# Adjacency symmetrisation reworked: one job form per row and column group, diagonal groups included, with a longer mirror lag

A Trainium2 kernel in raw Bass, reviewed for correctness before it was run.

## The reference

~~~python
import numpy as np
import jax
import jax.numpy as jnp
def _softmax(x, axis=-1):
    return jax.nn.softmax(x, axis=axis)
def _gelu(x):
    return jax.nn.gelu(x, approximate=True)
def _silu(x):
    return jax.nn.silu(x)
def _sigmoid(x):
    return jax.nn.sigmoid(x)
def _layernorm(x, axis=-1, eps=1e-05):
    m = jnp.mean(x, axis=axis, keepdims=True)
    v = jnp.var(x, axis=axis, keepdims=True)
    return (x - m) / jnp.sqrt(v + eps)
def _scatter_add(tgt, idx, src, axis=0):
    return tgt.at[idx].add(src)
def _segment_sum(src, seg, n):
    return jax.ops.segment_sum(src, seg, n)
kernel_name = 'mk_adj_preln_d1_adj_r2_3937d6'
def setup_inputs(seed: int=0):
    np.random.seed(seed)
    _w = jnp.asarray
    def _rec_inputs():
        import jax
        import jax.numpy as jnp
        _gk = jax.random.key(seed)
        x = 7.22e-05 + 1 * jax.random.normal(jax.random.fold_in(_gk, 1), (8, 2048, 128), jnp.float32)
        _a = jax.random.bernoulli(jax.random.fold_in(_gk, 2), 0.000976562, (2048, 2048))
        _a = jnp.logical_or(_a, jnp.swapaxes(_a, -1, -2))
        _a = jnp.logical_or(_a, jnp.eye(2048, dtype=bool))
        _af = _a.astype(jnp.float32)
        _af = _af * jax.random.uniform(jax.random.fold_in(_gk, 3), (2048, 2048), jnp.float32, 0.05, 0.119748)
        adj = _af
        return (x, adj)
    x, adj = _rec_inputs()
    def _L0_gnn_setup():
        import jax, jax.numpy as jnp
        import numpy as np
        B, N, F_IN, F_OUT = (8, 2048, 128, 128)
        key = jax.random.key(seed)
        k1, k2, k3 = jax.random.split(key, 3)
        H = jax.random.normal(k1, (B, N, F_IN), dtype=jnp.float32)
        W = jax.random.normal(k2, (F_IN, F_OUT), dtype=jnp.float32) * (1.0 / np.sqrt(F_IN))
        A = jax.random.normal(k3, (N, N), dtype=jnp.float32) * (1.414 * np.sqrt(2.0 / (N + N)))
        return {'H': H, 'W': W, 'A': A}
    _L0_gnn_all = _L0_gnn_setup()
    _L0_gnn_in = {k: v for k, v in _L0_gnn_all.items() if k in ('W',)}
    del _L0_gnn_all
    return {'x': x, 'adj': adj, 'L0_gnn_W': _L0_gnn_in['W']}
def reference(x, adj, L0_gnn_W):
    import jax
    import jax.numpy as jnp
    def _L0_gnn_ref(H, W, A):
        import jax, jax.numpy as jnp
        import numpy as np
        B, N, F_IN, F_OUT = (8, 2048, 128, 128)
        HW = jnp.einsum('bnf,fo->bno', H, W)
        A_norm = jax.nn.relu((A + A.T) * 0.5)
        D = jnp.sum(A_norm, axis=1)
        D_safe = jnp.where(D > 0, D, 1.0)
        d_inv_sqrt = jnp.where(D > 0, D_safe ** (-0.5), 0.0)
        DAD = d_inv_sqrt[:, None] * A_norm * d_inv_sqrt[None, :]
        L_norm = jnp.eye(N, dtype=H.dtype) - DAD
        out = jnp.einsum('nm,bmo->bno', L_norm, HW)
        return jax.nn.relu(out)
    h = jnp.maximum(_layernorm(x, axis=-1), 0.0)
    x = x + _L0_gnn_ref(h, L0_gnn_W, adj)
    return x
_drawn_inputs = setup_inputs
def setup_inputs(seed=0):
    import zlib
    import numpy as np
    out = dict(_drawn_inputs(seed))
    spreads = {}
    factors = {}
    for name, (base, spread) in spreads.items():
        noise = np.random.default_rng([zlib.crc32(name.encode()), seed]).standard_normal(out[name].shape)
        drawn = base * np.exp(spread * noise) if base else spread * noise
        out[name] = jnp.asarray(drawn.astype(out[name].dtype))
    for name, factor in factors.items():
        out[name] = (out[name] * factor).astype(out[name].dtype)
    return out
~~~

## The kernel before

This version passed the check below.

~~~python
from contextlib import ExitStack
import concourse.bass as bass
from concourse import mybir
from concourse.alu_op_type import AluOpType as ALU
F32 = mybir.dt.float32
F16 = mybir.dt.float16
U32 = mybir.dt.uint32
ACT = mybir.ActivationFunctionType
AX_X = mybir.AxisListType.X
P = 128
GRP = 4
WIDE = GRP * P
EPS = 1e-5
L_SCALE = 2.0 ** 14
H_SCALE = 2.0 ** 10
X_EARLY_SLOTS = (0, 1, 2, 2, 4, 5, 6, 7)
X_EARLY = len(X_EARLY_SLOTS)
MIRROR_LAG = 2
X_RING = 3
LN_SLOTS = 6
STATS_LEAD = 3
LN_OPS = 7
TMP_SLOTS = 2
LEAD = 3
def gnn_layer(nc, x, adj, w, out):
    B, N, F = x.shape
    T = N // P
    G = T // GRP
    HALVES = B // GRP
    STEPS = G * T
    assert (HALVES, F, w.shape[1]) == (2, P, P)
    jobs, jobs_of_row = [], []
    for n in range(T):
        first = len(jobs)
        if n % GRP == GRP - 1:
            jobs += [("diag", n // GRP, 0), ("diag", n // GRP, 1)]
        jobs += [("pair", n, g) for g in range(n // GRP)]
        jobs_of_row.append(range(first, len(jobs)))
    sums_in_job = [1 if kind == "pair" else 2 for kind, _, _ in jobs]
    sums_to = [sum(sums_in_job[:j + 1]) for j in range(len(jobs))]
    pairs = [j for j, job in enumerate(jobs) if job[0] == "pair"]
    pair_no = {j: q for q, j in enumerate(pairs)}
    plan = []
    for row in jobs_of_row:
        steps, pending = [], []
        for j in row:
            steps.append(("job", j))
            if j in pair_no:
                pending.append(j)
            if len(pending) > MIRROR_LAG:
                steps.append(("mirror", pending.pop(0)))
        plan.append(steps + [("x", None)] + [("mirror", j) for j in pending])
    x_slot = list(X_EARLY_SLOTS)
    x_slot += [T + i for i in range(T - X_EARLY)]
    x_slot += [2 * T + (STEPS - T) * i // T for i in range(T)]
    drow_slot = [T] + [T + T * g - LEAD - 2 for g in range(1, G)]
    assert max(x_slot) + 2 < T + STEPS
    x_at = {}
    for u, slot in enumerate(x_slot):
        x_at.setdefault(slot, []).append(u)
    turned = []
    for slot in range(T + STEPS):
        turned += [("drow", g) for g in range(G) if drow_slot[g] == slot] + [("x", u) for u in x_at.get(slot, [])]
    turn_no = {job: i for i, job in enumerate(turned)}
    x_v = x.rearrange("(h b) (t p) f -> h t p b f", b=GRP, p=P)
    out_v = out.rearrange("(h b) (t p) f -> h t p b f", b=GRP, p=P)
    adj_v = adj.rearrange("(t p) m -> t p m", p=P)
    with ExitStack() as ctx:
        def sb(name, shape, dt=F32):
            return ctx.enter_context(nc.sbuf_tensor(name, shape, dt))
        def sem(name):
            return ctx.enter_context(nc.semaphore(name))
        S = sb("S", [P, T, N])
        L16 = S[:].bitcast(F16)
        hw_hi = sb("hw_hi", [P, HALVES, T, WIDE], F16)
        hw_lo = sb("hw_lo", [P, HALVES, T, WIDE], F16)
        x_ring = sb("x_ring", [P, X_RING, WIDE])
        hT = sb("hT", [P, 2, WIDE])
        tmp = sb("tmp", [P, TMP_SLOTS, WIDE])
        drow = sb("drow", [P, WIDE])
        sums = sb("sums", [P, GRP, WIDE])
        res = sb("res", [P, 2, WIDE])
        ident = sb("ident", [P, P])
        w_sb = sb("w_sb", [P, P])
        svec = sb("svec", [P, P])
        stats = sb("stats", [P, 2, GRP, 6])
        mv = sb("mv", [P, LN_SLOTS, GRP, 2])
        lnt = sb("lnt", [P, 2, 4, GRP])
        mhalf = sb("mhalf", [P, GRP])
        deg_part = sb("deg_part", [P, T, G])
        deg = sb("deg", [P, 6, T])
        dcol = sb("dcol", [P, T])
        ndcol = sb("ndcol", [P, T])
        ones, w_abs, w_raw, w_inv = (res[:, 0, i * P:(i + 1) * P] for i in range(4))
        w_sum = res[:, 1, 0:P]
        ones_col = sb("ones_col", [P, 1])
        ps = ctx.enter_context(nc.psum_tensor("ps", [P, 8, WIDE], F32))
        def hw_bank(u):
            return ps[:, 6 if u < X_EARLY else 6 + (u - X_EARLY) % 2, :]
        early = [half16[:, 1].rearrange("p t w -> p (t w)").bitcast(F32) for half16 in (hw_hi, hw_lo)]
        def x_buf(u, b0=0, b1=GRP):
            if u < T:
                k = u % (T // 2)
                return early[u // (T // 2)][:, k * WIDE + b0 * P:k * WIDE + b1 * P]
            return x_ring[:, (u - T) % X_RING, b0 * P:b1 * P]
        adj_in = [sem(f"adj_in{n}") for n in range(T)]
        w_in = sem("w_in")
        x_early_in = [sem(f"x_early_in{u}") for u in range(T)]
        x_ring_in = [sem(f"x_ring_in{s}") for s in range(X_RING)]
        sums_in = [sem(f"sums_in{s}") for s in range(GRP)]
        out_done = [sem(f"out_done{s}") for s in range(GRP)]
        ident_zero = sem("ident_zero")
        ident_ready = sem("ident_ready")
        w_chain = sem("w_chain")
        w_summed = sem("w_summed")
        a_turned = sem("a_turned")
        a_added = sem("a_added")
        s_ready = sem("s_ready")
        m_turned = sem("m_turned")
        m_taken = sem("m_taken")
        zeroed = sem("zeroed")
        deg_chain = sem("deg_chain")
        deg_safe = sem("deg_safe")
        deg_root = sem("deg_root")
        d_ready = sem("d_ready")
        stats_raw = sem("stats_raw")
        stats_ready = sem("stats_ready")
        ln_chain = sem("ln_chain")
        xn_ready = sem("xn_ready")
        xn_dve = sem("xn_dve")
        t_turned = sem("t_turned")
        t_taken = sem("t_taken")
        hw_done = sem("hw_done")
        hw_hi_ready = sem("hw_hi_ready")
        hw_lo_ready = sem("hw_lo_ready")
        l_diag = sem("l_diag")
        l_scaled = sem("l_scaled")
        l_hi_ready = sem("l_hi_ready")
        l_lo_ready = sem("l_lo_ready")
        prod_done = sem("prod_done")
        prod_taken = sem("prod_taken")
        sum_ready = sem("sum_ready")
        def load_x(queue, u):
            done = x_early_in[u] if u < T else x_ring_in[(u - T) % X_RING]
            queue.dma_start(x_buf(u).rearrange("p (b f) -> p b f", b=GRP), x_v[u // T, u % T]).then_inc(done, 16)
        block = ctx.enter_context(nc.Block())
        @block.sync
        def _(sp):
            load_x(sp, 0)
            sp.dma_start(w_raw, w).then_inc(w_in, 16)
            for u in range(1, X_EARLY):
                load_x(sp, u)
            for n in range(T):
                sp.dma_start(S[:, n, :], adj_v[n]).then_inc(adj_in[n], 16)
            for u in range(X_EARLY, T + X_RING):
                load_x(sp, u)
            for half in range(HALVES):
                for g in range(G):
                    first = GRP * (half * G + g)
                    for nb in range(GRP):
                        if first:
                            sp.wait_ge(out_done[nb], 4 * first)
                        sp.dma_start(sums[:, nb, :].rearrange("p (b f) -> p b f", b=GRP),
                                     x_v[half, GRP * g + nb]).then_inc(sums_in[nb], 16)
                    for nb in range(GRP):
                        sp.wait_ge(sum_ready, first + nb + 1)
                        sp.dma_start(out_v[half, GRP * g + nb],
                                     sums[:, nb, :].rearrange("p (b f) -> p b f", b=GRP)).then_inc(out_done[nb], 16)
            for nb in range(GRP):
                sp.wait_ge(out_done[nb], 16 * HALVES * G)
        @block.gpsimd
        def _(pool):
            nc.gpsimd.memset(ident[:], 0.0).then_inc(ident_zero, 1)
            nc.gpsimd.memset(mhalf[:], -0.5).then_inc(ident_zero, 1)
            pool.wait_ge(ident_zero, 2)
            nc.gpsimd.affine_select(out=ident[:], in_=ident[:], compare_op=ALU.not_equal, fill=1.0, base=0,
                                    pattern=[[-1, P]], channel_multiplier=1).then_inc(ident_ready, 1)
            for u in range(HALVES * T):
                neg_mean, v, y, t = (lnt[:, u % 2, i, :] for i in range(4))
                at = LN_OPS * u
                pool.wait_ge(stats_ready, u + 1)
                if 2 <= u < X_EARLY + 2:
                    pool.wait_ge(xn_dve, u - 1)
                nc.gpsimd.tensor_scalar(v, mv[:, u % LN_SLOTS, :, 1], 1.0, EPS, ALU.mult, ALU.add).then_inc(ln_chain, 1)
                nc.gpsimd.tensor_scalar(neg_mean, mv[:, u % LN_SLOTS, :, 0], -1.0, 0.0, ALU.mult,
                                        ALU.add).then_inc(ln_chain, 1)
                pool.wait_ge(ln_chain, at + 1)
                nc.gpsimd.tensor_tensor(y, v, mhalf[:], ALU.pow).then_inc(ln_chain, 1)
                pool.wait_ge(ln_chain, at + 3)
                nc.gpsimd.tensor_tensor(t, v, y, ALU.mult).then_inc(ln_chain, 1)
                pool.wait_ge(ln_chain, at + 4)
                nc.gpsimd.tensor_tensor(t, t, y, ALU.mult).then_inc(ln_chain, 1)
                pool.wait_ge(ln_chain, at + 5)
                nc.gpsimd.tensor_scalar(t, t, -0.5, 1.5, ALU.mult, ALU.add).then_inc(ln_chain, 1)
                pool.wait_ge(ln_chain, at + 6)
                nc.gpsimd.tensor_tensor(y, y, t, ALU.mult).then_inc(ln_chain, 1)
                pool.wait_ge(ln_chain, at + 7)
                for b in range(GRP // 2 if u < X_EARLY else 0, GRP):
                    xs = x_buf(u, b, b + 1)
                    last = nc.gpsimd.tensor_scalar(xs, xs, neg_mean[:, b:b + 1], y[:, b:b + 1], ALU.add, ALU.mult)
                last.then_inc(xn_ready, 1)
        @block.scalar
        def _(act):
            def take_hT(u):
                act.wait_ge(t_turned, turn_no[("x", u)] + 1)
                if u >= 2:
                    act.wait_ge(hw_done, u - 1)
                nc.scalar.activation(hT[:, u % 2, :], ps[:, 4 + turn_no[("x", u)] % 2, :],
                                     ACT.Relu).then_inc(t_taken, 1)
                if T <= u < HALVES * T - X_RING:
                    load_x(act, u + X_RING)
            def take_drow(g):
                act.wait_ge(t_turned, turn_no[("drow", g)] + 1)
                if g:
                    act.wait_ge(l_scaled, T * g)
                nc.scalar.activation(drow[:], ps[:, 4 + turn_no[("drow", g)] % 2, :], ACT.Copy).then_inc(t_taken, 1)
            def split_hw_hi(u):
                act.wait_ge(hw_done, u + 1)
                nc.scalar.activation(hw_hi[:, u // T, u % T, :], hw_bank(u),
                                     ACT.Copy).then_inc(hw_hi_ready, 1)
            def split_l_hi(t):
                g, mt = t // T, t % T
                act.wait_ge(l_scaled, t + 1)
                nc.scalar.activation(L16[:, mt, 2 * g * WIDE:(2 * g + 1) * WIDE], tmp[:, t % TMP_SLOTS, :],
                                     ACT.Copy).then_inc(l_hi_ready, 1)
            def x_work(slot):
                for u in x_at.get(slot - 1, []):
                    split_hw_hi(u)
                for u in x_at.get(slot, []):
                    take_hT(u)
            act.wait_ge(ident_ready, 1)
            nc.scalar.activation(deg[:, 5, 0:1], ident[:, 0:1], ACT.Sqrt)
            def relu_s(j):
                kind, a, b = jobs[j]
                for i in range(sums_in_job[j]):
                    mt, g = (a, b) if kind == "pair" else (GRP * a + 2 * b + i, a)
                    act.wait_ge(a_added, sums_to[j] - sums_in_job[j] + i + 1)
                    piece = S[:, mt, g * WIDE:(g + 1) * WIDE]
                    nc.scalar.activation(piece, piece, ACT.Relu,
                                         accum_out=deg_part[:, mt, g:g + 1]).then_inc(s_ready, 1)
            def take_mirror(j):
                _, n, g = jobs[j]
                q = pair_no[j]
                act.wait_ge(m_turned, q + 1)
                nc.scalar.activation(S[:, GRP * g:GRP * (g + 1), n * P:(n + 1) * P],
                                     ps[:, 2 * (j % 2) + 1, :].rearrange("p (k c) -> p k c", k=GRP),
                                     ACT.Copy).then_inc(m_taken, 1)
            act.wait_ge(zeroed, 1)
            for slot in range(T):
                for what, j in plan[slot]:
                    if what == "job":
                        relu_s(j)
                    elif what == "mirror":
                        take_mirror(j)
                    else:
                        x_work(slot)
            act.wait_ge(deg_safe, 1)
            nc.scalar.activation(deg[:, 3, :], deg[:, 2, :], ACT.Sqrt).then_inc(deg_root, 1)
            for tau in range(STEPS):
                if tau == 0:
                    take_drow(0)
                    for t in range(LEAD):
                        split_l_hi(t)
                if tau + LEAD < STEPS:
                    split_l_hi(tau + LEAD)
                for g in range(1, G):
                    if drow_slot[g] == T + tau:
                        take_drow(g)
                x_work(T + tau)
        @block.vector
        def _(dve):
            def statistics(u):
                if u < T:
                    dve.wait_ge(x_early_in[u], 16)
                else:
                    dve.wait_ge(x_ring_in[(u - T) % X_RING], 16 * ((u - T) // X_RING + 1))
                if u >= LN_SLOTS:
                    dve.wait_ge(xn_ready, u - LN_SLOTS + 1)
                for b in range(GRP):
                    nc.vector.bn_stats(stats[:, u % 2, b, :], x_buf(u, b, b + 1)).then_inc(stats_raw, 1)
                for b in range(GRP):
                    dve.wait_ge(stats_raw, GRP * u + b + 1)
                    last = nc.vector.bn_aggr(mv[:, u % LN_SLOTS, b, :], stats[:, u % 2, b, :])
                last.then_inc(stats_ready, 1)
            def normalise(u):
                dve.wait_ge(ln_chain, LN_OPS * (u + 1))
                for b in range(GRP // 2):
                    xs = x_buf(u, b, b + 1)
                    last = nc.vector.tensor_scalar(xs, xs, lnt[:, u % 2, 0, b:b + 1], lnt[:, u % 2, 2, b:b + 1],
                                                   ALU.add, ALU.mult)
                last.then_inc(xn_dve, 1)
            def split_hw_lo(u):
                dve.wait_ge(hw_hi_ready, u + 1)
                nc.vector.tensor_tensor(hw_lo[:, u // T, u % T, :], hw_bank(u),
                                        hw_hi[:, u // T, u % T, :], ALU.subtract).then_inc(hw_lo_ready, 1)
            def x_work(slot):
                for u in x_at.get(slot - 2, []):
                    if u >= X_EARLY:
                        split_hw_lo(u)
                for u in x_at.get(slot + 1, []):
                    if u < X_EARLY:
                        normalise(u)
                for u in x_at.get(slot + STATS_LEAD, []):
                    statistics(u)
                for u in x_at.get(slot - 1, []):
                    if u < X_EARLY:
                        split_hw_lo(u)
            def add_transposed(j):
                kind, a, b = jobs[j]
                bank = 2 * (j % 2)
                dve.wait_ge(a_turned, j + 1 if kind == "pair" else j + 2 - b)
                for i in range(sums_in_job[j]):
                    mt, g = (a, b) if kind == "pair" else (GRP * a + 2 * b + i, a)
                    piece = S[:, mt, g * WIDE:(g + 1) * WIDE]
                    nc.vector.tensor_tensor(piece, ps[:, bank + i, :], piece, ALU.add).then_inc(a_added, 1)
            def scale_l(t):
                g, mt = t // T, t % T
                buf = tmp[:, t % TMP_SLOTS, :]
                if mt == 0:
                    dve.wait_ge(t_taken, turn_no[("drow", g)] + 1)
                if t >= TMP_SLOTS:
                    dve.wait_ge(l_lo_ready, t - TMP_SLOTS + 1)
                ins = nc.vector.scalar_tensor_tensor(buf, S[:, mt, g * WIDE:(g + 1) * WIDE], ndcol[:, mt:mt + 1],
                                                     drow[:], ALU.mult, ALU.mult)
                if mt // GRP == g:
                    ins.then_inc(l_diag, 1)
                    dve.wait_ge(l_diag, mt + 1)
                    d = buf[:, (mt % GRP) * P:(mt % GRP + 1) * P]
                    ins = nc.vector.scalar_tensor_tensor(d, ident[:], L_SCALE, d, ALU.mult, ALU.add)
                ins.then_inc(l_scaled, 1)
            def split_l_lo(t):
                g, mt = t // T, t % T
                dve.wait_ge(l_hi_ready, t + 1)
                nc.vector.tensor_tensor(L16[:, mt, (2 * g + 1) * WIDE:(2 * g + 2) * WIDE], tmp[:, t % TMP_SLOTS, :],
                                        L16[:, mt, 2 * g * WIDE:(2 * g + 1) * WIDE],
                                        ALU.subtract).then_inc(l_lo_ready, 1)
            def take_product(e):
                dve.wait_ge(prod_done, e + 1)
                if e >= 2:
                    dve.wait_ge(sum_ready, e - 1)
                nc.vector.scalar_tensor_tensor(
                    res[:, e % 2, :].rearrange("p (b f) -> p b f", b=GRP),
                    ps[:, e % GRP, :].rearrange("p (b f) -> p b f", b=GRP), 0.0,
                    svec[:].unsqueeze(1).to_broadcast([P, GRP, P]), ALU.max, ALU.mult).then_inc(prod_taken, 1)
            def add_x(e):
                dve.wait_ge(prod_taken, e + 1)
                dve.wait_ge(sums_in[e % GRP], 16 * (e // GRP + 1))
                nc.vector.tensor_tensor(sums[:, e % GRP, :], res[:, e % 2, :], sums[:, e % GRP, :],
                                        ALU.add).then_inc(sum_ready, 1)
            def finish_group(first):
                take_product(first)
                for nb in range(1, GRP):
                    take_product(first + nb)
                    add_x(first + nb - 1)
                add_x(first + GRP - 1)
            nc.vector.memset(ones, 1.0).then_inc(w_chain, 1)
            nc.vector.memset(ones_col[:], 1.0)
            nc.vector.memset(deg_part[:], 0.0).then_inc(zeroed, 1)
            dve.wait_ge(w_in, 16)
            nc.vector.scalar_tensor_tensor(w_abs, w_raw, -1.0, w_raw, ALU.mult, ALU.max).then_inc(w_chain, 1)
            for slot in range(STATS_LEAD):
                for u in x_at.get(slot, []):
                    statistics(u)
            for u in x_at.get(0, []):
                normalise(u)
            dve.wait_ge(w_summed, 1)
            nc.vector.tensor_scalar(w_sum, ps[:, 6, 0:P], 1e-30, None, ALU.max).then_inc(w_chain, 1)
            dve.wait_ge(w_chain, 3)
            nc.vector.tensor_scalar(w_sum.bitcast(U32), w_sum.bitcast(U32), 0x7F800000, None,
                                    ALU.bitwise_and).then_inc(w_chain, 1)
            dve.wait_ge(w_chain, 4)
            nc.vector.reciprocal(w_inv, w_sum).then_inc(w_chain, 1)
            nc.vector.tensor_scalar(svec[:], w_sum, 1.0 / (L_SCALE * H_SCALE), None, ALU.mult)
            dve.wait_ge(w_chain, 5)
            nc.vector.scalar_tensor_tensor(w_sb[:], w_raw, H_SCALE, w_inv, ALU.mult, ALU.mult).then_inc(w_chain, 1)
            for slot in range(T):
                for what, j in plan[slot]:
                    if what == "job":
                        add_transposed(j)
                    elif what == "x":
                        x_work(slot)
            D, none, safe, root, y, t = (deg[:, i, :] for i in range(6))
            dve.wait_ge(s_ready, sums_to[-1])
            nc.vector.reduce_sum(D, deg_part[:], AX_X).then_inc(deg_chain, 1)
            dve.wait_ge(deg_chain, 1)
            dve.wait_ge(m_turned, len(pairs))
            nc.vector.tensor_tensor(D[:, 0:T - GRP], ps[:, 7, 0:T - GRP], D[:, 0:T - GRP],
                                    ALU.add).then_inc(deg_chain, 1)
            dve.wait_ge(deg_chain, 2)
            dve.wait_ge(m_taken, len(pairs))
            nc.vector.tensor_scalar(none, D, 0.0, None, ALU.is_le).then_inc(deg_chain, 1)
            dve.wait_ge(deg_chain, 3)
            nc.vector.tensor_tensor(safe, D, none, ALU.add).then_inc(deg_safe, 1)
            dve.wait_ge(deg_root, 1)
            nc.vector.reciprocal(y, root).then_inc(deg_chain, 1)
            dve.wait_ge(deg_chain, 4)
            nc.vector.tensor_tensor(t, safe, y, ALU.mult).then_inc(deg_chain, 1)
            dve.wait_ge(deg_chain, 5)
            nc.vector.tensor_tensor(t, t, y, ALU.mult).then_inc(deg_chain, 1)
            dve.wait_ge(deg_chain, 6)
            nc.vector.tensor_scalar(t, t, -0.5, 1.5, ALU.mult, ALU.add).then_inc(deg_chain, 1)
            nc.vector.tensor_scalar(none, D, 0.0, None, ALU.is_gt).then_inc(deg_chain, 1)
            dve.wait_ge(deg_chain, 7)
            nc.vector.tensor_tensor(y, y, t, ALU.mult).then_inc(deg_chain, 1)
            dve.wait_ge(deg_chain, 9)
            nc.vector.tensor_tensor(dcol[:], y, none, ALU.mult).then_inc(d_ready, 1)
            nc.vector.scalar_tensor_tensor(ndcol[:], y, -L_SCALE, none, ALU.mult, ALU.mult).then_inc(deg_chain, 1)
            dve.wait_ge(deg_chain, 10)
            for tau in range(STEPS):
                if tau == 0:
                    scale_l(0)
                    for t in range(LEAD):
                        scale_l(t + 1)
                        split_l_lo(t)
                elif tau % T == 0:
                    finish_group(GRP * (tau // T - 1))
                if tau + LEAD + 1 < STEPS:
                    scale_l(tau + LEAD + 1)
                if tau + LEAD < STEPS:
                    split_l_lo(tau + LEAD)
                x_work(T + tau)
            for first in range(GRP * (G - 1), GRP * G * HALVES, GRP):
                finish_group(first)
        @block.tensor
        def _(pe):
            pe.wait_ge(w_chain, 2)
            nc.tensor.matmul(ps[:, 6, 0:P], ones, w_abs, start=True, stop=True).then_inc(w_summed, 1)
            pe.wait_ge(ident_ready, 1)
            def turn_adj(j):
                kind, a, b = jobs[j]
                bank = 2 * (j % 2)
                if j >= 2:
                    pe.wait_ge(a_added, sums_to[j - 2])
                if kind == "pair":
                    for i in range(GRP):
                        last = nc.tensor.transpose(ps[:, bank, i * P:(i + 1) * P],
                                                   S[:, GRP * b + i, a * P:(a + 1) * P], ident[:])
                else:
                    before = sum(1 for p in pairs if p < j)
                    if before:
                        pe.wait_ge(m_taken, before)
                    for i in range(2):
                        r = GRP * a + 2 * b + i
                        for k in range(GRP):
                            last = nc.tensor.transpose(ps[:, bank + i, k * P:(k + 1) * P],
                                                       S[:, GRP * a + k, r * P:(r + 1) * P], ident[:])
                last.then_inc(a_turned, 1)
            def turn_mirror(j):
                _, n, g = jobs[j]
                q = pair_no[j]
                pe.wait_ge(s_ready, sums_to[j])
                if q >= 2:
                    pe.wait_ge(m_taken, q - 1)
                for i in range(GRP):
                    block = S[:, n, (GRP * g + i) * P:(GRP * g + i + 1) * P]
                    nc.tensor.transpose(ps[:, 2 * (j % 2) + 1, i * P:(i + 1) * P], block, ident[:])
                    last = nc.tensor.matmul(ps[:, 7, GRP * g + i:GRP * g + i + 1], block, ones_col[:],
                                            start=(q == 0 and i == 0), stop=(j == pairs[-1] and i == GRP - 1),
                                            skip_group_check=True)
                last.then_inc(m_turned, 1)
            def turn(job):
                i = turn_no[job]
                if i >= 2:
                    pe.wait_ge(t_taken, i - 1)
                for k in range(GRP):
                    if job[0] == "x":
                        src = x_buf(job[1], k, k + 1)
                    else:
                        src = dcol[:, GRP * job[1] + k:GRP * job[1] + k + 1].to_broadcast([P, P])
                    last = nc.tensor.transpose(ps[:, 4 + i % 2, k * P:(k + 1) * P], src, ident[:])
                last.then_inc(t_turned, 1)
            def multiply_w(u):
                pe.wait_ge(t_taken, turn_no[("x", u)] + 1)
                if u == 0:
                    pe.wait_ge(w_chain, 6)
                if u:
                    pe.wait_ge(hw_lo_ready, u if u <= X_EARLY else u - 1)
                for b in range(GRP):
                    last = nc.tensor.matmul(hw_bank(u)[:, b * P:(b + 1) * P], hT[:, u % 2, b * P:(b + 1) * P],
                                            w_sb[:], start=True, stop=True)
                last.then_inc(hw_done, 1)
            def x_work(slot):
                for u in x_at.get(slot - 1, []):
                    multiply_w(u)
                for u in x_at.get(slot, []):
                    pe.wait_ge(xn_ready, u + 1)
                    if u < X_EARLY:
                        pe.wait_ge(xn_dve, u + 1)
                    turn(("x", u))
            rows_in = 0
            for slot in range(T):
                if jobs_of_row[slot]:
                    for n in range(rows_in, slot + 1):
                        pe.wait_ge(adj_in[n], 16)
                    rows_in = slot + 1
                for what, j in plan[slot]:
                    if what == "job":
                        turn_adj(j)
                    elif what == "mirror":
                        turn_mirror(j)
                    else:
                        x_work(slot)
            def products(g, half, mt, taken, blocks=range(GRP)):
                for nb in blocks:
                    if mt == 0 and taken is not None:
                        pe.wait_ge(prod_taken, taken + nb + 1)
                    acc = ps[:, nb, :]
                    hi, lo = (L16[:, mt, bass.ds(g * (2 * WIDE) + part * WIDE + nb * P, P)] for part in (0, 1))
                    nc.tensor.matmul(acc, hi, hw_hi[:, half, mt, :], start=(mt == 0), stop=False)
                    nc.tensor.matmul(acc, hi, hw_lo[:, half, mt, :], start=False, stop=False)
                    last = nc.tensor.matmul(acc, lo, hw_hi[:, half, mt, :], start=False, stop=(mt == T - 1))
                    if mt == T - 1:
                        last.then_inc(prod_done, 1)
            for tau in range(STEPS):
                g, mt = tau // T, tau % T
                for gg in range(G):
                    if drow_slot[gg] == T + tau:
                        if gg == 0:
                            pe.wait_ge(d_ready, 1)
                        turn(("drow", gg))
                x_work(T + tau)
                pe.wait_ge(l_lo_ready, tau + 1)
                if g == 0:
                    pe.wait_ge(hw_lo_ready, mt + 1)
                products(g, 0, mt, GRP * (g - 1) if g else None)
            pe.wait_ge(hw_lo_ready, HALVES * T)
            with pe.Fori(0, G) as g:
                for nb in range(GRP):
                    for mt in range(T):
                        products(g, 1, mt, g * GRP + GRP * (G - 1), [nb])
_INS = ["x", "adj", "L0_gnn_W"]
def kernel(**inputs):
    import numpy as _np
    import concourse.bacc as _bacc
    from concourse import mybir as _mybir
    from concourse.bass_utils import run_bass_kernel_spmd as _run
    nc = _bacc.Bacc("TRN2", target_bir_lowering=False, num_devices=1, dynamic_dma_scratch_size=1024)
    arrays, args = {}, []
    for name in _INS:
        a = _np.ascontiguousarray(inputs[name])
        arrays[f"in_{name}_dram"] = a
        args.append(nc.dram_tensor(f"in_{name}_dram", a.shape, _mybir.dt.from_np(a.dtype), kind="ExternalInput").ap())
    x = arrays["in_x_dram"]
    out = nc.dram_tensor("out_0_dram", x.shape, _mybir.dt.from_np(x.dtype), kind="ExternalOutput").ap()
    gnn_layer(nc, *args, out)
    r = _run(nc, [arrays], core_ids=[0])
    return r.results[0]["out_0_dram"]
~~~

## The change

The change lets symmetrisation of the adjacency's diagonal groups start as soon as each row of tiles arrives, instead of waiting for a whole group of four rows. Every row `n` now handles only its lower triangle, in jobs `(n, g, k)` where the diagonal group takes `k = n % GRP + 1` blocks. The upper blocks, those inside a diagonal group included, are produced by transposing the finished lower blocks. Mirrors run three jobs behind, alternate between two PSUM banks by mirror number, and also feed the column sums that complete the degrees.

~~~diff
--- before.py
+++ after.py
@@ -14,9 +14,9 @@
 L_SCALE = 2.0 ** 14
 H_SCALE = 2.0 ** 10
 X_EARLY_SLOTS = (0, 1, 2, 2, 4, 5, 6, 7)
 X_EARLY = len(X_EARLY_SLOTS)
-MIRROR_LAG = 2
+MIRROR_LAG = 3
 X_RING = 3
 LN_SLOTS = 6
 STATS_LEAD = 3
 LN_OPS = 7
@@ -28,29 +28,22 @@
     G = T // GRP
     HALVES = B // GRP
     STEPS = G * T
     assert (HALVES, F, w.shape[1]) == (2, P, P)
-    jobs, jobs_of_row = [], []
-    for n in range(T):
-        first = len(jobs)
-        if n % GRP == GRP - 1:
-            jobs += [("diag", n // GRP, 0), ("diag", n // GRP, 1)]
-        jobs += [("pair", n, g) for g in range(n // GRP)]
-        jobs_of_row.append(range(first, len(jobs)))
-    sums_in_job = [1 if kind == "pair" else 2 for kind, _, _ in jobs]
-    sums_to = [sum(sums_in_job[:j + 1]) for j in range(len(jobs))]
-    pairs = [j for j, job in enumerate(jobs) if job[0] == "pair"]
-    pair_no = {j: q for q, j in enumerate(pairs)}
-    plan = []
-    for row in jobs_of_row:
-        steps, pending = [], []
-        for j in row:
-            steps.append(("job", j))
-            if j in pair_no:
-                pending.append(j)
-            if len(pending) > MIRROR_LAG:
-                steps.append(("mirror", pending.pop(0)))
-        plan.append(steps + [("x", None)] + [("mirror", j) for j in pending])
+    jobs = [(n, g, GRP if g < n // GRP else n % GRP + 1) for n in range(T) for g in range(n // GRP + 1)]
+    mirrors = [j for j, (n, g, k) in enumerate(jobs) if n != GRP * g]
+    mirror_no = {j: q for q, j in enumerate(mirrors)}
+    mirror_blocks = [k - (n // GRP == g) for n, g, k in jobs]
+    plan, pending = [[] for _ in range(T)], []
+    for j, (n, g, _) in enumerate(jobs):
+        plan[n].append(("job", j))
+        if j in mirror_no:
+            pending.append(j)
+        if len(pending) > MIRROR_LAG:
+            plan[n].append(("mirror", pending.pop(0)))
+        if g == n // GRP:
+            plan[n].append(("x", None))
+    plan[T - 1] += [("mirror", j) for j in pending]
     x_slot = list(X_EARLY_SLOTS)
     x_slot += [T + i for i in range(T - X_EARLY)]
     x_slot += [2 * T + (STEPS - T) * i // T for i in range(T)]
     drow_slot = [T] + [T + T * g - LEAD - 2 for g in range(1, G)]
@@ -230,21 +223,18 @@
                     take_hT(u)
             act.wait_ge(ident_ready, 1)
             nc.scalar.activation(deg[:, 5, 0:1], ident[:, 0:1], ACT.Sqrt)
             def relu_s(j):
-                kind, a, b = jobs[j]
-                for i in range(sums_in_job[j]):
-                    mt, g = (a, b) if kind == "pair" else (GRP * a + 2 * b + i, a)
-                    act.wait_ge(a_added, sums_to[j] - sums_in_job[j] + i + 1)
-                    piece = S[:, mt, g * WIDE:(g + 1) * WIDE]
-                    nc.scalar.activation(piece, piece, ACT.Relu,
-                                         accum_out=deg_part[:, mt, g:g + 1]).then_inc(s_ready, 1)
+                n, g, k = jobs[j]
+                act.wait_ge(a_added, j + 1)
+                piece = S[:, n, g * WIDE:g * WIDE + k * P]
+                nc.scalar.activation(piece, piece, ACT.Relu, accum_out=deg_part[:, n, g:g + 1]).then_inc(s_ready, 1)
             def take_mirror(j):
-                _, n, g = jobs[j]
-                q = pair_no[j]
+                n, g, _ = jobs[j]
+                k, q = mirror_blocks[j], mirror_no[j]
                 act.wait_ge(m_turned, q + 1)
-                nc.scalar.activation(S[:, GRP * g:GRP * (g + 1), n * P:(n + 1) * P],
-                                     ps[:, 2 * (j % 2) + 1, :].rearrange("p (k c) -> p k c", k=GRP),
+                nc.scalar.activation(S[:, GRP * g:GRP * g + k, n * P:(n + 1) * P],
+                                     ps[:, 2 * (q % 2) + 1, 0:k * P].rearrange("p (k c) -> p k c", k=k),
                                      ACT.Copy).then_inc(m_taken, 1)
             act.wait_ge(zeroed, 1)
             for slot in range(T):
                 for what, j in plan[slot]:
@@ -305,15 +295,12 @@
                 for u in x_at.get(slot - 1, []):
                     if u < X_EARLY:
                         split_hw_lo(u)
             def add_transposed(j):
-                kind, a, b = jobs[j]
-                bank = 2 * (j % 2)
-                dve.wait_ge(a_turned, j + 1 if kind == "pair" else j + 2 - b)
-                for i in range(sums_in_job[j]):
-                    mt, g = (a, b) if kind == "pair" else (GRP * a + 2 * b + i, a)
-                    piece = S[:, mt, g * WIDE:(g + 1) * WIDE]
-                    nc.vector.tensor_tensor(piece, ps[:, bank + i, :], piece, ALU.add).then_inc(a_added, 1)
+                n, g, k = jobs[j]
+                dve.wait_ge(a_turned, j + 1)
+                piece = S[:, n, g * WIDE:g * WIDE + k * P]
+                nc.vector.tensor_tensor(piece, ps[:, 2 * (j % 2), 0:k * P], piece, ALU.add).then_inc(a_added, 1)
             def scale_l(t):
                 g, mt = t // T, t % T
                 buf = tmp[:, t % TMP_SLOTS, :]
                 if mt == 0:
@@ -379,16 +366,15 @@
                         add_transposed(j)
                     elif what == "x":
                         x_work(slot)
             D, none, safe, root, y, t = (deg[:, i, :] for i in range(6))
-            dve.wait_ge(s_ready, sums_to[-1])
+            dve.wait_ge(s_ready, len(jobs))
             nc.vector.reduce_sum(D, deg_part[:], AX_X).then_inc(deg_chain, 1)
             dve.wait_ge(deg_chain, 1)
-            dve.wait_ge(m_turned, len(pairs))
-            nc.vector.tensor_tensor(D[:, 0:T - GRP], ps[:, 7, 0:T - GRP], D[:, 0:T - GRP],
-                                    ALU.add).then_inc(deg_chain, 1)
+            dve.wait_ge(m_turned, len(mirrors))
+            nc.vector.tensor_tensor(D[:, 0:T - 1], ps[:, 7, 0:T - 1], D[:, 0:T - 1], ALU.add).then_inc(deg_chain, 1)
             dve.wait_ge(deg_chain, 2)
-            dve.wait_ge(m_taken, len(pairs))
+            dve.wait_ge(m_taken, len(mirrors))
             nc.vector.tensor_scalar(none, D, 0.0, None, ALU.is_le).then_inc(deg_chain, 1)
             dve.wait_ge(deg_chain, 3)
             nc.vector.tensor_tensor(safe, D, none, ALU.add).then_inc(deg_safe, 1)
             dve.wait_ge(deg_root, 1)
@@ -426,37 +412,26 @@
             pe.wait_ge(w_chain, 2)
             nc.tensor.matmul(ps[:, 6, 0:P], ones, w_abs, start=True, stop=True).then_inc(w_summed, 1)
             pe.wait_ge(ident_ready, 1)
             def turn_adj(j):
-                kind, a, b = jobs[j]
-                bank = 2 * (j % 2)
+                n, g, k = jobs[j]
                 if j >= 2:
-                    pe.wait_ge(a_added, sums_to[j - 2])
-                if kind == "pair":
-                    for i in range(GRP):
-                        last = nc.tensor.transpose(ps[:, bank, i * P:(i + 1) * P],
-                                                   S[:, GRP * b + i, a * P:(a + 1) * P], ident[:])
-                else:
-                    before = sum(1 for p in pairs if p < j)
-                    if before:
-                        pe.wait_ge(m_taken, before)
-                    for i in range(2):
-                        r = GRP * a + 2 * b + i
-                        for k in range(GRP):
-                            last = nc.tensor.transpose(ps[:, bank + i, k * P:(k + 1) * P],
-                                                       S[:, GRP * a + k, r * P:(r + 1) * P], ident[:])
+                    pe.wait_ge(a_added, j - 1)
+                for i in range(k):
+                    last = nc.tensor.transpose(ps[:, 2 * (j % 2), i * P:(i + 1) * P],
+                                               S[:, GRP * g + i, n * P:(n + 1) * P], ident[:])
                 last.then_inc(a_turned, 1)
             def turn_mirror(j):
-                _, n, g = jobs[j]
-                q = pair_no[j]
-                pe.wait_ge(s_ready, sums_to[j])
+                n, g, _ = jobs[j]
+                k, q = mirror_blocks[j], mirror_no[j]
+                pe.wait_ge(s_ready, j + 1)
                 if q >= 2:
                     pe.wait_ge(m_taken, q - 1)
-                for i in range(GRP):
+                for i in range(k):
                     block = S[:, n, (GRP * g + i) * P:(GRP * g + i + 1) * P]
-                    nc.tensor.transpose(ps[:, 2 * (j % 2) + 1, i * P:(i + 1) * P], block, ident[:])
+                    nc.tensor.transpose(ps[:, 2 * (q % 2) + 1, i * P:(i + 1) * P], block, ident[:])
                     last = nc.tensor.matmul(ps[:, 7, GRP * g + i:GRP * g + i + 1], block, ones_col[:],
-                                            start=(q == 0 and i == 0), stop=(j == pairs[-1] and i == GRP - 1),
+                                            start=(q == 0 and i == 0), stop=(j == mirrors[-1] and i == k - 1),
                                             skip_group_check=True)
                 last.then_inc(m_turned, 1)
             def turn(job):
                 i = turn_no[job]
@@ -486,14 +461,10 @@
                     pe.wait_ge(xn_ready, u + 1)
                     if u < X_EARLY:
                         pe.wait_ge(xn_dve, u + 1)
                     turn(("x", u))
-            rows_in = 0
             for slot in range(T):
-                if jobs_of_row[slot]:
-                    for n in range(rows_in, slot + 1):
-                        pe.wait_ge(adj_in[n], 16)
-                    rows_in = slot + 1
+                pe.wait_ge(adj_in[slot], 16)
                 for what, j in plan[slot]:
                     if what == "job":
                         turn_adj(j)
                     elif what == "mirror":
~~~

## The check

The check is the build for the chip, then a run in the instruction-level simulator with its race detector on. The run must end, and the outputs must be finite and agree with the reference within bounds. The ways it can end:

A. it passes
B. a data race: two accesses to the same memory (SBUF, PSUM or DRAM) that nothing orders, a PSUM bank conflict among them
C. a semaphore race: a wait that different increments can meet, or an increment or clear that is not ordered with a wait and can change what the wait sees
D. deadlock or hang: instructions wait on each other for ever, whether the build finds the cycle, the simulator stops, or the run times out
E. NaN or inf turns up in an output or on the way
F. wrong values: finite, but they differ from the reference by more than the check allows
G. a read of memory that was never written or still holds another tile's data, or an access out of bounds
H. the build refuses the kernel: no space, an operand or instruction that the hardware rules do not allow, or a check of the builder such as low-precision accumulation
I. the chip stops the program with an error

## The review, before the run

**Coverage.** There are 4·(1+2+3+4) = 40 jobs. Job `(n, g, k)` adds `S[:, GRP * g + i, n*P:...]` transposed for `i < k`, so it covers exactly the blocks (n, m) with m ≤ n. The four jobs with `n == GRP * g` hold only a diagonal block, leaving 36 mirrors. `mirror_blocks` is `k`, or `k - 1` in the diagonal group, so each upper block (m, n) is written once and no diagonal block is mirrored.

**Raw operands in `S`.** `turn_adj` must read block (m, n) before anything changes it.
- Row m's own jobs stop at column block m, so for m < n the only writer is the mirror of this same job. That write follows `a_turned`, `a_added`, `s_ready` and `m_turned`.
- The diagonal block is read by PE and then updated in place by DVE after `dve.wait_ge(a_turned, j + 1)`.
- Other mirrors write other blocks, so the longer lag exposes no reader.

**DMA to compute.** `pe.wait_ge(adj_in[slot], 16)` runs in every slot, so slot n has waited for rows 0 to n. DVE and ACT inherit that order through `a_turned` and `a_added`.

**PSUM banks.**
- Add banks are 0 and 2, chosen by `j % 2`. `a_added >= j - 1` means job j-2, the last user, has been read.
- Mirror banks are 1 and 3, chosen by `q % 2`. `m_taken >= q - 1` means mirror q-2 has been copied. Using `q` matters because jobs without a mirror break the parity of `j`.
- No job spills into `bank + 1` any more, so the old diagonal wait on `m_taken` is not needed.
- Products reuse banks 0–3 only after `d_ready` and `l_lo_ready`, which follow `m_taken` 36 on DVE.

**Bank 7 degree sums.** This place deserves the least trust.
- The only `start=True` is at q = 0, i = 0, for job (1, 0, 2), column 0. As the Trainium skill's PSUM page describes, it clears the bank's written bits, so later columns overwrite on first touch and then add.
- Column 1 first appears in job (2, 0, 3), column 14 in job (15, 3, 4). Columns 0–14 are all written, matching `D[:, 0:T - 1]`; row 15 has no larger n.
- The transposes write other banks and cannot clear these bits.
- `stop` falls on `i == k - 1` with `k` the mirror count 3, the true last matmul.
- The next use of bank 7 is `hw_bank(9)`, after PE has waited for `d_ready`.

**Degrees.** Each `deg_part[n, g]` is written once from m ≤ n. Groups above the diagonal keep the memset zero, ordered by `zeroed`. Column sums supply the rows n > m, so each off-diagonal block counts once per side and a diagonal block once.

**Counts.** `a_turned`, `a_added` and `s_ready` each rise once per job, to 40. `m_turned` and `m_taken` reach 36. The final waits use `len(jobs)` and `len(mirrors)`. Each semaphore has one incrementing engine.

**Deadlock.** PE, ACT and DVE walk the same `plan`.
- The first mirror is job 1, placed after job 4 in slot 4. Its `s_ready` 2 needs only the relu of jobs 0 and 1.
- Every cross-engine wait points to an earlier plan step or the producing half of the same step.
- Each row has exactly one `("x", None)`, so early x work still runs in all 16 slots. Slot 3, with its two pending products, waits only on slot-3 x work or earlier.
- The three leftover mirrors run at the end of slot 15 on both PE and ACT.

**Overwriting `S` with `L16`.** DVE has waited for `s_ready`, `m_turned` and `m_taken` in full before `scale_l`. ACT has copied every mirror before `split_l_hi`.

**Shapes and names.** `0:k * P` rearranged with `k=k` matches `[P, k, P]`, also for k = 1. DVE and ACT read only the columns transposed for that job. No use of `pairs`, `sums_to` or `jobs_of_row` remains. SBUF allocation is unchanged.

**Numerics.** The arithmetic for pairs is as before, and diagonal-group upper blocks are now transposed copies. The missing 0.5 cancels in the normalisation.

Chances: A 0.91, B 0.03, C 0.01, D 0.015, E 0.005, F 0.015, G 0.005, H 0.01, I 0.00.
Forecast: A

## The result

The version passed the check.

## Why

The run ended with finite outputs that agreed with the reference, and the race detector was on. The earlier version passed too, so the unchanged layer-norm, weight and product code has support of its own. Why the changed code holds has to be read from its lines.

**Mirror banks.** PE writes bank `2 * (q % 2) + 1` after `pe.wait_ge(m_taken, q - 1)`, which proves that ACT has copied mirror q-2, the last user of that bank. The index `q` matters because jobs with `n == GRP * g` have no mirror. Job 4 is (4, 0, 4) with q = 3, job 5 is (4, 1, 1) without a mirror, and job 6 is (5, 0, 4) with q = 4. Had `j % 2` been kept, mirrors 3 and 4 would both use bank 1. PE would then write it after only three mirrors were known taken, while ACT might still read mirror 3. The old code could use `j` because its mirrorless diagonal jobs came in twos.

**Add banks.** Job j uses bank `2 * (j % 2)`, and `pe.wait_ge(a_added, j - 1)` proves that DVE has read job j-2. No job writes `bank + i` any more, so the old diagonal wait on `m_taken` has nothing left to protect.

**Raw blocks in `S`.** Job (n, g, k) reads rows `GRP * g + i` in column block n. Rows above n keep raw data there until this job's own mirror writes it, because their own jobs stop at the diagonal. The mirror comes after `a_turned`, `a_added`, `s_ready` and `m_turned` for that job. A lag of 3, and a queue that now crosses rows, therefore takes no operand from another job.

**Degrees.** The row sums cover m ≤ n and bank 7 adds the blocks with n > m. `mirror_blocks` subtracts one block in the diagonal group, so a diagonal block is counted once. Using `k` there would count eleven of the sixteen diagonal blocks twice: the four jobs with `n == GRP * g` have no mirror, and column 15 lies outside `D[:, 0:T - 1]`. Leaving `0:T - GRP` would drop columns 12 to 14. Either slip gives finite, wrong degrees.

**Bank 7 bits.** One `start` at q = 0, i = 0 clears the bank's bits. Each later column overwrites on first touch and then adds, the behaviour that the Trainium skill's PSUM page gives. Columns 0 to 14 are all written before DVE reads them after `m_turned` 36. A `start` at the beginning of each column would clear the bits of columns still accumulating and lose partial sums.

**Progress.** PE, ACT and DVE walk one `plan`. Slots 0 to 2 now also wait for their rows before early x work, as later slots already did, but SP issues all adjacency loads without waiting on compute. The line `plan[T - 1] += ...` flushes the last three mirrors. Without it `m_turned` would stop at 33 while DVE waits for 36.

The alternatives with a slip were not run. The result does not show whether the change made the kernel faster, or how close the numbers came to the bound.

## On a chip

No chip run is shown, so speed and numerical agreement on hardware stay open. By the Trainium skill's PSUM page, a mistake in accumulation bits gives wrong numbers without an error, while a bank collision raises one; the code's waits keep PE, DVE and ACT apart by whole banks on banks 0 to 3. One inherited point rests on engine order alone: `nc.vector.memset(ones_col[:], 1.0)` has no increment of its own, and PE learns of it only through increments of later DVE instructions, first the one that brings `w_chain` to 2.

## The review in hindsight

The forecast was right. The deciding steps were the mirror parity ("Using `q` matters because jobs without a mirror break the parity of `j`") and the bank 7 count, where the review named columns 0 to 14, the single `start` and the true last matmul. Placing the first mirror after job 4 in slot 4, and the last three at the end of slot 15, supported the deadlock argument for mirrors.

Two passages are looser than their conclusions. The progress argument says that every cross-engine wait points into the plan, but DVE and PE also wait on Pool's `ln_chain` and `xn_ready`, which lie outside it. It also passes over the fact that early x work in slots 0 to 2 now stands behind row arrivals too. What closes that is SP's adjacency loads, which carry no wait; the review did not quote them.

"Each semaphore has one incrementing engine" holds for the five job semaphores listed just before it. It would be false of `x_ring_in`, whose loads are issued by both SP and ACT, though the change does not touch that semaphore.

## What to carry to other kernels

When a change makes some jobs skip a stage, recount every bank parity and wait that was indexed by job number, and index that stage by its own counter. When a triangular sweep takes over diagonal groups, count each block's share in row sums and column sums, and check the slice widths and the last-matmul flag. When a delayed queue crosses loop rows, check that it is flushed and that the final waits equal the total.
